# A change to a kernel

A Trainium2 kernel in raw Bass. Each change is traced through the code before it is run; then its result is given, and at the end why.

## The inputs

From the reference program:

~~~python
kernel_name = 'mk_adaln_ffn_d2_seqx_r4_2459a0'
~~~

The reference program's inputs, by name, type and shape:

~~~text
x: float32 [2, 1024, 256]
itok_Sx32_0_1023: int32 [1024, 32]
condB_uprev: float32 [2]
itok_B_0_15: int32 [2]
mask_SxS_bk0: bool [1024, 1024]
mask_Sx32_bk1: bool [1024, 32]
L0_cond_Wq: float32 [256, 256]
L0_cond_bq: float32 [256]
L0_cond_Wk: float32 [256, 256]
L0_cond_bk: float32 [256]
L0_cond_Wv: float32 [256, 256]
L0_cond_bv: float32 [256]
L0_cond_Wo: float32 [256, 256]
L0_cond_bo: float32 [256]
L0_ffn_w1: float32 [256, 1024]
L0_ffn_b1: float32 [1024]
L0_ffn_w2: float32 [1024, 256]
L0_ffn_b2: float32 [256]
L1_cond_fc1_w: float32 [1024, 256]
L1_cond_fc1_b: float32 [1024]
L1_cond_fc2_w: float32 [192, 1024]
L1_cond_fc2_b: float32 [192]
L1_cond_experts_w: float32 [16, 64, 1024]
L1_cond_experts_b: float32 [16, 64]
L1_ffn_router_w: float32 [8, 256]
L1_ffn_expert_weights: float32 [8, 256, 256]
~~~

## The kernel

This version passes the check below. Parts that the changes do not touch are left out, as marked.

~~~python
import concourse.bass as bass
from concourse import mybir
from contextlib import ExitStack
import numpy as np
F32 = mybir.dt.float32
F32R = mybir.dt.float32r
F16 = mybir.dt.float16
BF16 = mybir.dt.bfloat16
I32 = mybir.dt.int32
U8 = mybir.dt.uint8
U32 = mybir.dt.uint32
ALU = mybir.AluOpType
ACT = mybir.ActivationFunctionType
AX = mybir.AxisListType
P = 128
B, S, D, H = 2, 1024, 256, 16
DH = D // H
K_SPARSE = 32
N = B * S
KD = D // P
WIDTH = 1024
KW = WIDTH // P
# ... lines 23 to 25 left out
HG = 4
GROUPS = H // HG
# ... lines 28 to 33 left out
SCALE = 1.0 / 4.0
BIG = 1.0e30
FMAX = 3.0e38
# ... lines 37 to 47 stand in the diff
STEPS = 8
KEY_SETS = FEW_KEYS // 32
EQ_RING = 8
HALF = NQ // 2
FILLS = 2 * UNITS
SLOTS = 3
LEAD, SPLIT = 4, 6
# ... lines 55 to 62 left out
        self.T = keys
# ... lines 64 to 74 left out
def bass_adaln_ffn(nc, io, out):
    ctx = ExitStack()
    with ctx:
        def sb(name, shape, dt, at=ctx):
            return at.enter_context(nc.sbuf_tensor(name, shape, dt))
        def sem(name):
            return ctx.enter_context(nc.semaphore(name))
        cst = sb("cst", [P, C_END], F32)
        ident, headmask, iota8 = cst[:, C_ID:C_ID + P], cst[:, C_HM:C_HM + 8], cst[:, C_E8:C_E8 + 8]
        keyno, sum32 = cst[:, C_KEY:C_KEY + KEY_SETS], cst[:, C_SUM:C_SUM + 32]
        attT = sb("attT", [P, KD, N], F32)
        cols = sb("cols", [P, 20], F32)
# ... lines 87 to 91 left out
        psS = ctx.enter_context(nc.psum_tensor("psS", [P, 2, 512], F32))
        psO = ctx.enter_context(nc.psum_tensor("psO", [P, 2, 512], F32))
        psM = ctx.enter_context(nc.psum_tensor("psM", [P, 2, 512], F32))
# ... lines 95 to 99 left out
        Pr = sb("Pr", [P, 2 * HG, 1024], F32, actx)
# ... lines 101 to 108 left out
        L = {k: sem("ld_" + k) for k in ("cst", "ramp", "x0", "x1", "wqkv", "bqkv", "idx", "entries", "u", "small", "cols", "mask")}
        s = {k: sem(k) for k in ("consts_ready", "idx_ready", "lam_exp", "self_setup", "greatest", "greatest_full",
# ... lines 111 to 127 left out
        def setup_dve(dve):
            dve.wait_ge(L["idx"], 32)
# ... lines 130 to 141 left out
            dve.wait_ge(L["cst"], 16)
            nc.vector.tensor_copy(ident16[:, :], ident).then_inc(s["consts_ready"], 1)
            dve.wait_ge(s["greatest_full"], 1)
            nc.vector.tensor_reduce(flags[0:1, 1:2], psM[0:1, 0, 0:P], AX.X, ALU.max).then_inc(s["self_setup"], 1)
# ... lines 146 to 151 left out
        def setup_tensor(pe):
            pe.wait_ge(s["greatest"], 1)
            pe.wait_ge(L["cst"], 16)
            nc.tensor.transpose(psM[0:1, 0, 0:P], flags[:, 0:1], ident).then_inc(s["greatest_full"], 1)
# ... lines 156 to 162 left out
        def setup_act(act):
            act.wait_ge(L["u"], 16)
            nc.scalar.activation(lam[:, 1, :], lam[:, 0, :], ACT.Exp, scale=-ALPHA).then_inc(s["lam_exp"], 1)
        class Few:
            dense = False
            def __init__(self, at):
                self.s = {k: sem("few_" + k) for k in FEW_SEMS}
# ... lines 170 to 180 left out
                self.OTs = sb("few_OTs", [P, S], F32, at)
# ... lines 182 to 215 left out
            def due(self):
                n_jobs = UNITS * JOBS
                for t in range(-LEAD, n_jobs + LAG + 20):
# ... lines 219 to 225 left out
                    for tt in range(NT):
                        ahead = n + LEAD - tt
# ... lines 228 to 237 left out
                    for half in range(2):
                        after = n - 6 - half
                        if after >= 0 and after % HG == 0 and after // HG < 2 * UNITS:
                            yield f"values{half}", after // HG
                    if n >= 11 and (n - 11) % JOBS == 0 and (n - 11) // JOBS < UNITS:
                        yield "take", (n - 11) // JOBS
                    if n >= 13 and (n - 13) % JOBS == 0 and (n - 13) // JOBS < UNITS:
# ... lines 245 to 250 stand in the diff
                        if n - n_jobs == after:
                            yield "ahead", j
# ... lines 253 to 260 left out
            def query_halves(self, f):
                u, half = divmod(f, 2)
# ... lines 263 to 265 left out
            def misc_order(self):
                order = []
                for what, i in [*self.opening(), *self.due()]:
                    if what == "guard_keys" and i % 2 == 0:
                        order += [("qg_out", i), ("qg_out", i + 1), ("kt_out", i // 2)]
                    if what == "score_keys":
# ... lines 272 to 277 stand in the diff
                        order += [("at_out", 2 * i), ("at_out", 2 * i + 1)]
                return order
            def misc_bank(self, name, i):
                return psM[:, self.bank_of[name, i], :]
            def prepare(self):
                order = self.misc_order()
                self.order = order
                self.bank_of = {key: n % 2 for n, key in enumerate(order)}
            def pool(self, pool):
                nc.gpsimd.memset(self.Qa[:, :, :, :, :].bitcast(F32), 0.0).then_inc(self.s["cleared"], 1)
                nc.gpsimd.memset(self.Ka[:, :, :, :].bitcast(F32), 0.0).then_inc(self.s["cleared"], 1)
                nc.gpsimd.memset(self.KP[:, :, :, :].bitcast(F32), 0.0).then_inc(self.s["cleared"], 1)
                pool.wait_ge(self.s["cleared"], 2)
# ... lines 291 to 298 stand in the diff
                        pool.wait_ge(self.s["kt_out"], i // 2 + 1)
                        if i >= 2:
# ... lines 301 to 306 left out
                    if what == "logs":
                        pool.wait_ge(self.s["log_hi"], 1)
                        nc.gpsimd.tensor_tensor(self.LL[:, :, :], self.logs, self.LH[:, :, :].bitcast(F32),
                                                ALU.subtract).then_inc(self.s["log_lo"], 1)
                    if what == "fill":
                        pool.wait_ge(self.s["q_hi"], i + 1)
                        q, qa = self.query_halves(i)
                        nc.gpsimd.tensor_tensor(qa[:, :, :, 32:48], q, qa[:, :, :, 0:16].bitcast(F32),
                                                ALU.subtract).then_inc(self.s["q_lo"], 1)
                    if what == "split_keys":
                        b, g = divmod(i, GROUPS)
                        for tt in range(NT):
# ... lines 319 to 326 left out
                            nc.gpsimd.tensor_tensor(ka[:, :, 16:32], k, ka[:, :, 0:16].bitcast(F32),
                                                    ALU.subtract).then_inc(self.s["ka_ready"], 1)
            def tensor(self, pe):
                order = self.order
                at = {key: n for n, key in enumerate(order)}
                tiles = list(self.projected_tiles())
# ... lines 333 to 339 stand in the diff
                pe.wait_ge(s["idx_ready"], 1)
                pe.wait_ge(self.s["consts"], 3)
                for what, i in self.opening():
                    if what == "spread":
                        if i >= 2:
                            pe.wait_ge(self.s["bc_out"], i - 1)
                        flat = self.spread_bank(i)[:, :, :].rearrange("p a b -> p (a b)")
# ... lines 347 to 353 left out
                    if what == "project":
                        if i == 0:
                            pe.wait_ge(L["x0"], 16)
                            pe.wait_ge(L["wqkv"], 16)
# ... lines 358 to 361 left out
                        if b and not is_q and tt == 0:
                            pe.wait_ge(L["x1"], 16)
                        w0, w1 = (0, D) if is_q else (D, 3 * D)
# ... lines 365 to 384 left out
                    if what == "turn_counts":
# ... lines 386 to 388 left out
                        flat = psO[:, :, :].rearrange("p a b -> p (a b)")
                        for m in range(HALF):
                            for tt in range(NT):
                                a = m * FEW_KEYS + tt * P
                                q0 = (i * HALF + m) * P
                                mm = nc.tensor.matmul(flat[:, a:a + P], self.W[:, tt, q0:q0 + P], self.identb[:, :],
                                                      start=True, stop=True)
# ... lines 396 to 401 stand in the diff
                            pe.wait_ge(self.s["s_exp"], 2 * JOBS * UNITS)
                        dense_tensor(pe, jobs[i:i + 1])
                    if what == "guard_keys":
                        self.turn_keys(pe, misc, i)
# ... lines 406 to 412 left out
                    if what == "query_rows":
                        pe.wait_ge(self.s["q_lo"], i // 2 + 1)
# ... lines 415 to 502 left out
            def act(self, act):
                act.wait_ge(L["cst"], 16)
                nc.scalar.copy(self.identb[:, :], ident).then_inc(self.s["consts"], 1)
                nc.scalar.copy(self.ident32[:, :], ident).then_inc(self.s["consts"], 1)
                nc.scalar.copy(self.sum16[:, :], sum32).then_inc(self.s["consts"], 1)
                for what, i in [*self.opening(), *self.due()]:
# ... lines 509 to 513 left out
                    if what == "counted":
                        for tt in range(NT):
                            act.wait_ge(self.s["eq_used"], STEPS * NT - NT + 1 + tt)
                            bank = psS if tt else psG
                            nc.scalar.copy(self.W[:, tt, :], bank[:, :, :].rearrange("p a b -> p (a b)")).then_inc(self.s["w_out"], 1)
                    if what == "logs":
# ... lines 520 to 522 left out
                        nc.scalar.copy(self.LH[:, :, :], self.logs).then_inc(self.s["log_hi"], 1)
                    if what == "fill":
                        if i == 0:
                            act.wait_ge(self.s["cleared"], 4)
                            act.wait_ge(self.s["proj_out"], B * (NT + NQ))
                        if i >= SLOTS:
                            act.wait_ge(self.s["qa_full"], (i - SLOTS + 1) * HALF // 2)
# ... lines 530 to 537 stand in the diff
                        attention_hi(act, 0)
                    if what == "ahead":
                        if i == 0:
                            act.wait_ge(self.s["g_scores"], 2 * JOBS * UNITS)
                            act.wait_ge(L["cols"], 16)
                        dense_act(act, jobs[i:i + 1])
                    if what == "guard_keys" and i % 2 == 0:
                        if i >= 4:
                            act.wait_ge(self.s["g_scores"], 2 * JOBS * (i - 2))
                        for k in range(2):
                            act.wait_ge(self.s["qg_full"], i + k + 1)
                            nc.scalar.copy(QG[:, (i // 2) % 2, k * 512:k * 512 + 512],
                                           self.misc_bank("qg_out", i + k)).then_inc(self.s["qg_out"], 1)
# ... lines 551 to 553 left out
                        nc.scalar.copy(self.KT[:, :], self.misc_bank("kt_out", i // 2)[:, 0:FEW_KEYS]).then_inc(self.s["kt_out"], 1)
                    if what == "score_keys":
# ... lines 556 to 564 left out
                        nc.scalar.copy(kp[AUG:P, 1::2, :], ps[AUG:P, :, :]).then_inc(self.s["kp_out"], 1)
                    if what == "query_rows":
# ... lines 567 to 569 left out
                            act.wait_ge(self.s["s_scores"], 2 * JOBS * (u - 1))
                        ps = self.misc_bank("qat_out", i).rearrange("p (a t) -> p a t", t=2 * P)
                        nc.scalar.copy(self.QAT[:, u % 2, :, st * P:st * P + 2 * P], ps).then_inc(self.s["qat_out"], 1)
# ... lines 573 to 578 stand in the diff
                            act.wait_ge(self.s["s_scores"], 2 * i + f + 1)
                            nc.scalar.activation(Pr[:, i % JOBS, 512 * f:512 * f + 512], psS[:, f, :],
                                                 ACT.Exp, scale=SCALE).then_inc(self.s["s_exp"], 1)
                    if what == "take":
# ... lines 583 to 585 left out
                        nc.scalar.copy(self.OTs[:, :], psO[:, :, :].rearrange("p a b -> p (a b)")).then_inc(self.s["ot_out"], 1)
                    if what == "turn":
                        b, half = divmod(i, GROUPS // 2)
                        for k in range(2):
# ... lines 590 to 593 left out
                            nc.scalar.copy(attT[:, half, t0:t0 + 512], self.misc_bank("at_out", n)).then_inc(
                                *((s["attention_done"], 1) if last else (self.s["at_out"], 1)))
            def vector(self, dve):
# ... lines 597 to 600 left out
                def projected(n):
                    dve.wait_ge(self.s["proj_full"], n + 1)
                    if n == 0:
                        dve.wait_ge(L["bqkv"], 16)
# ... lines 605 to 617 left out
                for what, i in self.opening():
# ... lines 619 to 635 left out
                    if what == "logs":
                        dve.wait_ge(self.s["ln_out"], 1)
                        nc.vector.tensor_scalar(self.marks, self.W[:, :, :], 0.0, -BIG, ALU.is_equal,
                                                ALU.mult).then_inc(self.s["none_ready"], 1)
                        dve.wait_ge(self.s["none_ready"], 1)
# ... lines 641 to 650 stand in the diff
                            dve.wait_ge(self.s["qa_full"], (f - SLOTS) * HALF // 2 + st // 2 + 1)
                        if i == 0:
                            dve.wait_ge(self.s["cleared"], 4)
# ... lines 654 to 678 left out
        class Attention:
            def __init__(self, sh, tag, at):
                self.sh = sh
                self.s = {k: sem(k + tag) for k in ATTENTION_SEMS}
# ... lines 683 to 718 left out
            def compare(self, eng, who, m, k, op):
                mine = [j for j in range(K_SPARSE) if self.lister(j) == who]
                e, n = m * len(mine) + mine.index(k), self.RINGS[who]
                if e == 0:
                    eng.wait_ge(L["ramp"], 16)
# ... lines 724 to 834 left out
            def tensor(self, pe):
                sh = self.sh
                log = []
                def misc(kind, n):
                    if len(log) >= 2:
                        pe.wait_ge(self.s[log[-2][0]], log[-2][1] + 1)
                    log.append((kind, n))
                    return psM[:, len(log) % 2, :]
                pe.wait_ge(L["cst"], 16)
                def project(n):
                    if n >= 4:
                        pe.wait_ge(self.s["proj_out"], n - 3)
                    if n < B * sh.NT:
                        b, tt = divmod(n, sh.NT)
                        w0, w1 = D, 3 * D
                    else:
                        b, tt = divmod(n - B * sh.NT, S // P)
                        w0, w1 = 0, D
# ... lines 853 to 859 left out
                for c in range(sh.NC):
# ... lines 861 to 893 left out
                    for what, i in self.due(c):
                        u = i // JOBS
                        if what == "guard_keys":
                            b, g = divmod(i, GROUPS)
                            ug = u0 + i
                            half = ug // 2
# ... lines 900 to 948 left out
                        if what == "score":
# ... lines 950 to 953 left out
                            flat = psS[:, :, :].rearrange("p a b -> p (a b)")
# ... lines 955 to 998 left out
            def act(self, act):
                sh = self.sh
                mi = 0
                def misc():
                    nonlocal mi
                    mi += 1
                    return psM[:, mi % 2, :]
                for c in range(sh.NC):
# ... lines 1007 to 1019 left out
                    for what, i in self.due(c):
# ... lines 1021 to 1032 left out
                        if what == "guard_keys" and i % 2 == 0:
                            ug = u0 + i
                            half = ug // 2
# ... lines 1036 to 1095 left out
                        if what == "turn":
                            hg = u0 // 2 + i
                            b, half = divmod(i, GROUPS // 2)
# ... lines 1099 to 1122 left out
            def vector(self, dve):
# ... lines 1124 to 1137 left out
                def projected(n):
                    dve.wait_ge(self.s["proj_full"], n + 1)
                    if n == 0:
                        dve.wait_ge(L["bqkv"], 16)
# ... lines 1142 to 1230 left out
        with ExitStack() as at:
# ... lines 1232 to 1242 left out
            all_keys = Attention(Shape(S), f"_{S}", at)
        atts = [few_keys, all_keys]
        actx.close()
        class Split:
# ... lines 1247 to 1255 stand in the diff
        hT = Split("hT", [KW, QC])
        fc1 = Split("fc1", [KD, WIDTH])
        x1 = Split("x1", [KD, QC])
# ... lines 1259 to 1267 left out
        gate = sb("gate", [P, 4, 8], F32)
        pw = sb("pw", [P, 4], F32)
# ... lines 1270 to 1276 stand in the diff
        def flat(w, n0, n):
            out = []
            for part in (w.hi, w.lo):
                a = part[:]
                if len(a.shape) == 3:
                    a = a.rearrange("p a b -> p (a b)")
                elif len(a.shape) == 4:
                    a = a.rearrange("p a b c -> p (a b c)")
# ... lines 1285 to 1294 stand in the diff
        for b in range(B):
            late.append(("Wc", flat(WcB, b * 1024, 1024), [("fc2b", b)]))
        for h in range(KD * NE * D // 1024):
# ... lines 1298 to 1304 stand in the diff
            stage_loads[i % 2] += 16 * (2 if loads[0][0] == "fc2b" else 1)
# ... lines 1306 to 1312 stand in the diff
                if loads[0] == "fc2b":
                    st = st.rearrange("p (k o) -> p k o", o=P)
                    sp.dma_start(st[:, :, 0:P - PART], io["fc2b"]).then_inc(LD[f"ld_stage{i % 2}"], 16)
                    sp.dma_start(st[:, :, P - PART:P], io["experts"][:, bass.ds(eid[loads[1]], 1), :, :].rearrange(
                        "p a k o -> p (a k) o")).then_inc(LD[f"ld_stage{i % 2}"], 16)
                else:
                    sp.dma_start(st[:, 0:loads[2]], io[loads[0]][:, loads[1]:loads[1] + loads[2]]).then_inc(
                        LD[f"ld_stage{i % 2}"], 16)
        def split_hi(act, which):
            for i in which:
                act.wait_ge(LD[f"ld_stage{i % 2}"], load_values[i])
                hi = pieces[i][1][0]
                nc.scalar.copy(hi, staged[:, i % 2, 0:hi.shape[1]]).then_inc(LD["w_hi"], 1)
        def split_lo(engine, eng, which):
            for i in which:
                eng.wait_ge(LD["w_hi"], i + 1)
                hi, lo = pieces[i][1]
                engine.tensor_tensor(lo, staged[:, i % 2, 0:hi.shape[1]], hi.bitcast(F32),
# ... lines 1331 to 1349 stand in the diff
                    yield from jobs_of("h", c, range(KW // 2), "act")
                if c:
                    yield from jobs_of("router", c - 1, range(1), "dve")
                if c < CHUNKS:
                    yield from jobs_of("h", c, range(KW // 2, KW), "act")
                if c:
                    yield from jobs_of("experts", c - 1, range(behind), "dve")
                if c < CHUNKS:
                    yield from jobs_of("y", c, range(KD), "dve")
# ... lines 1359 to 1377 stand in the diff
            nc.tensor.matmul(ps, w[0], a[1], start=start, stop=False)
            nc.tensor.matmul(ps, w[1], a[0], start=False, stop=False)
            return nc.tensor.matmul(ps, w[0], a[0], start=False, stop=stop)
        def parts(t, *at):
            return t.hi[at], t.lo[at]
        ALL = slice(None)
        def dense_tensor(pe, part):
            def bank(e, n):
                if n >= 4:
                    pe.wait_ge(d["a_out" if e == "act" else "v_out"], n - 3)
                return (ABANK if e == "act" else VBANK)[n % 4]
            whole = set()
            def weights(name):
                if name not in whole:
                    whole.add(name)
                    for st in range(2):
                        pe.wait_ge(LD[f"w_lo{st}"], (ready_at[name] + 1 - st) // 2)
# ... lines 1395 to 1410 stand in the diff
                        pe.wait_ge(d["parts"], split_no["h", c, k])
                        mm = mm3(ps, parts(w2, ALL, k, cols_), parts(hT, ALL, k, ALL), k == 0, k == KW - 1)
                if stage == "gelu":
                    weights("fc1")
                    pe.wait_ge(d["parts"], split_no["y", c, KD - 1])
                    for k in range(KD):
                        mm = mm3(ps, parts(fc1, ALL, k, cols_), parts(x1, ALL, k, ALL), k == 0, k == KD - 1)
                if stage == "c":
                    weights("Wc")
                    for k in range(KW):
                        pe.wait_ge(d["parts"], split_no["gelu", c, k])
                        w = parts(WcA, ALL, k, ALL) if i == 0 else parts(WcB, ALL, c * QC // S, k, ALL)
                        mm = mm3(ps, w, parts(hT, ALL, k, ALL), k == 0, k == KW - 1)
                if stage == "router":
                    if c == 0:
                        pe.wait_ge(d["parts"], split_no["h", 0, 0])
                        pe.wait_ge(d["rw_ready"], 1)
                    pe.wait_ge(d["parts"], split_no["c", c, KD - 1])
                    for t in range(TT):
                        o = ps[:, t * 2 * NE:(t + 1) * 2 * NE]
                        for k in range(KD):
                            hi, lo = parts(cT, ALL, k, slice(t * P, t * P + P))
                            nc.tensor.matmul(o, hi, rw[:, k, :, :].rearrange("p a e -> p (a e)"), start=(k == 0), stop=False)
                            mm = nc.tensor.matmul(o[:, 0:NE], lo, rw[:, k, 0, :], start=False, stop=(k == KD - 1))
                if stage == "experts":
                    weights("ew")
                    t, j = divmod(i, 5)
                    if j == 0:
                        for k in range(KD):
                            mm = nc.tensor.transpose(ps[:, k * P:k * P + P], x1T[:, k, t * P:t * P + P], ident)
                    else:
                        for k in range(KD):
                            mm = mm3(ps, parts(cT, ALL, k, slice(t * P, t * P + P)),
                                     parts(ew, ALL, k, slice((j - 1) * 512, j * 512)), k == 0, k == KD - 1)
                mm.then_inc(d["a_full" if e == "act" else "v_full"], 1)
        LATE_AT = (("h", 2), ("h", 3), ("h", 5), ("h", 6), ("y", 0), ("y", 0), ("gelu", 1), ("gelu", 4), ("c", 0))
# ... lines 1447 to 1455 stand in the diff
                if stage == "y":
                    split_hi(act, late_at(stage, c, i))
                if (stage, c, i) == ("y", 0, 0) or stage == "gelu" and i == 2 and 0 < c < CHUNKS - 1:
# ... lines 1459 to 1463 left out
                    continue
                act.wait_ge(d["a_full"], n + 1)
# ... lines 1466 to 1474 stand in the diff
                    nc.scalar.activation(v, ps, ACT.Gelu, bias=f1b[:, i:i + 1]).then_inc(d["a_out"], 1)
                    split_hi(act, late_at(stage, c, i))
                if stage == "c":
                    if c == 0 and i == 0:
                        act.wait_ge(L["small"], 16 * 6)
                    nc.scalar.activation(v, ps, ACT.Identity,
                                         bias=cbias[:, c * QC // S, i:i + 1]).then_inc(d["a_out"], 1)
                    split_hi(act, late_at(stage, c, i))
# ... lines 1483 to 1489 stand in the diff
            split_lo(nc.gpsimd, pool, [i for i, at in zip(LATE, LATE_AT) if i % 2 == 0 and at[0] in ("h", "y")])
            attention_lo(pool, 1)
            split_lo(nc.gpsimd, pool, [i for i, at in zip(LATE, LATE_AT) if i % 2 == 0 and at[0] in ("gelu", "c")])
            for c in range(2, CHUNKS):
                attention_lo(pool, c)
        def dense_vector(dve, part, links):
# ... lines 1496 to 1501 left out
            def split(tile, v, at):
                link(nc.vector.tensor_copy(tile.hi[at], v))
                settle()
                nc.vector.tensor_tensor(tile.lo[at], v, tile.hi[at].bitcast(F32), ALU.subtract).then_inc(d["parts"], 1)
            for stage, c, i, e, n in part:
                at = (ALL, i, ALL)
                if (stage, c, i) == ("y", 0, 0):
                    dve.wait_ge(LD["ld_rw"], 16)
                    link(nc.vector.tensor_copy(rw[:, :, 0, :], rw_in[:, :, :]))
                    settle()
                    nc.vector.tensor_tensor(rw[:, :, 1, :], rw_in[:, :, :], rw[:, :, 0, :].bitcast(F32),
                                            ALU.subtract).then_inc(d["rw_ready"], 1)
# ... lines 1514 to 1523 stand in the diff
                        split(hT, v, at)
                    if stage == "gelu":
                        if i == 0:
# ... lines 1527 to 1536 stand in the diff
                ps = VBANK[n % 4]
                split_lo(nc.vector, dve, [k for k in late_at(stage, c, i) if k % 2])
                dve.wait_ge(d["v_full"], n + 1)
                if stage == "y":
                    if i == 0:
                        dve.wait_ge(LD["ld_residual"], 16 * (c + 1))
                        if c:
                            dve.wait_ge(d["a_full"], number["gelu", c - 1, KW - 1] + 1)
                            dve.wait_ge(d["v_full"], number["experts", c - 1, TT * 5 - 5] + 1)
                    nc.vector.scalar_tensor_tensor(x1T[:, i, :], ps, b2[:, i:i + 1], x1T[:, i, :],
                                                   ALU.add, ALU.add).then_inc(d["v_out"], 1)
                    dve.wait_ge(d["v_out"], n + 1)
                    split(x1, x1T[:, i, :], at)
                if stage == "router":
# ... lines 1551 to 1555 left out
                    nc.vector.tensor_tensor(lg[:, :, :], both[:, :, 0, :], lg[:, :, :], ALU.add).then_inc(d["v_out"], 1)
                    dve.wait_ge(d["v_out"], n + 1)
# ... lines 1558 to 1562 left out
                    nc.vector.tensor_tensor(dl[:, :, :], lg[:, :, :], top[:, :, 0:1].to_broadcast([P, TT, NE]),
                                            ALU.subtract).then_inc(d["rt_sub"], 1)
# ... lines 1565 to 1597 left out
                if stage == "experts":
                    t, j = divmod(i, 5)
                    k = c * TT + t
                    if j == 0:
# ... lines 1602 to 1604 left out
                        ins.then_inc(d["v_out"], 1)
                        dve.wait_ge(d["v_out"], n + 1)
                    else:
# ... lines 1608 to 1611 left out
                        nc.vector.scalar_tensor_tensor(y[:, k % 2, :], ps[:, D:2 * D], gate[:, t, e0 + 1:e0 + 2],
                                                       y[:, k % 2, :], ALU.mult, ALU.add).then_inc(d["v_out"], 1)
                        dve.wait_ge(d["v_out"], n + 1)
        block = ctx.enter_context(nc.Block())
        @block.sync
        def _(sp):
            sp.dma_start(idx4[:, :], io["idx4"]).then_inc(L["idx"], 16)
            sp.dma_start(msk4[:, :], io["msk4"]).then_inc(L["idx"], 16)
            sp.dma_start(lam[:, 0, :], io["u"]).then_inc(L["u"], 16)
            sp.dma_start(cst[:, :], io["consts"]).then_inc(L["cst"], 16)
            sp.dma_start(wqkv, io["wqkv"]).then_inc(L["wqkv"], 16)
            sp.dma_start(bqkv, io["bqkv"]).then_inc(L["bqkv"], 16)
            for b in range(B):
                sp.dma_start(xT[:, :, b * S:(b + 1) * S], io["xT"][:, :, b * S:(b + 1) * S]).then_inc(L[f"x{b}"], 16)
            sp.dma_start(small[:, 0:2], io["expert_id"]).then_inc(L["small"], 16)
            sp.dma_start(cols[:, :], io["cols"]).then_inc(L["cols"], 16)
            sp.wait_ge(L["small"], 16)
            eid = [sp.value_load(small[0:1, b:b + 1], min_val=0, max_val=15) for b in range(B)]
            for b in range(B):
                sp.dma_start(cbias[:, b, 0:1], io["cshared"][:, 0:1], allow_slow_non_contiguous=True).then_inc(L["small"], 16)
                sp.dma_start(cbias[0:64, b, 1:2], io["cshared"][0:64, 1:2], allow_slow_non_contiguous=True).then_inc(L["small"], 16)
            for b in range(B):
                sp.dma_start(cbias[64:128, b, 1:2],
# ... lines 1635 to 1640 stand in the diff
                sp.dma_start(idm[:, :, :], io["idm"]).then_inc(L["entries"], 16)
                sp.dma_start(iota16[:, :], io["ramp"]).then_inc(L["ramp"], 16)
                for c in range(att.sh.NC):
                    if c:
                        sp.wait_ge(att.s["bias_exp"], B * c)
# ... lines 1646 to 1651 stand in the diff
            sp.wait_ge(s["attention_done"], 1)
            sp.dma_start(rw_in[:, :, :], io["rw"]).then_inc(LD["ld_rw"], 16)
            sp.dma_start(x1T[:, :, :], io["xT"][:, :, 0:QC]).then_inc(LD["ld_residual"], 16)
            load_pieces(sp, LATE[2:], eid)
            k = 0
            for stage, c, i, e, n in jobs:
                if stage == "experts" and i == TT * 5 - 5 and c + 1 < CHUNKS:
                    sp.wait_ge(d["v_full"], n + 1)
                    sp.dma_start(x1T[:, :, :], io["xT"][:, :, (c + 1) * QC:(c + 2) * QC]).then_inc(LD["ld_residual"], 16)
                if stage == "experts" and i % 5 == 4:
                    sp.wait_ge(d["v_out"], n + 1)
                    t0 = (c * TT + i // 5) * P
                    sp.dma_start(out[t0:t0 + P, :], y[:, k % 2, :]).then_inc(d[f"stored{k % 2}"], 16)
                    k += 1
            for i in range(2):
                sp.wait_ge(d[f"stored{i}"], 16 * (k // 2))
        @block.gpsimd
        def _(pool):
            def work(att):
                att.pool(pool)
# ... lines 1672 to 1677 stand in the diff
        @block.tensor
        def _(pe):
            setup_tensor(pe)
            def work(att):
# ... lines 1682 to 1687 stand in the diff
        @block.scalar
        def _(act):
            setup_act(act)
            def work(att):
                att.act(act)
# ... lines 1693 to 1698 stand in the diff
                act.wait_ge(s["attention_done"], 1)
                dense_act(act, jobs[len(AHEAD_AT):])
            either(act, work)
        @block.vector
        def _(dve):
            setup_dve(dve)
# ... lines 1705 to 1715 stand in the diff
    c = np.zeros((P, C_END), np.float32)
    p = np.arange(P)
    c[:, C_ID:C_ID + P] = np.eye(P, dtype=np.float32)
# ... lines 1719 to 1723 left out
def kernel(x, itok_Sx32_0_1023, condB_uprev, itok_B_0_15, mask_SxS_bk0, mask_Sx32_bk1, L0_cond_Wq, L0_cond_bq,
# ... lines 1725 to 1729 left out
    def rows(a):
        a = np.asarray(a)
        return np.ascontiguousarray(a.reshape(a.shape[0] // P, P, -1).transpose(1, 0, 2))
# ... lines 1733 to 1740 left out
    A = np.asarray
    fc2b = np.zeros((2, P), np.float32)
    fc2b.reshape(-1)[0:SHARED] = A(L1_cond_fc2_b)
    arrays = {
# ... lines 1745 to 1752 left out
        "idm": np.ascontiguousarray(A(mask_Sx32_bk1).view(np.int32).reshape(S // P, P, K_SPARSE // 4).transpose(1, 0, 2)),
        "u": spread(condB_uprev),
        "expert_id": np.ascontiguousarray(A(itok_B_0_15).reshape(1, B)),
        "cols": np.ascontiguousarray(np.concatenate(
# ... lines 1757 to 1764 stand in the diff
        "fc2a": np.ascontiguousarray(rows(A(L1_cond_fc2_w).T)[:, :, 0:P]).reshape(P, -1),
        "fc2b": np.ascontiguousarray(rows(A(L1_cond_fc2_w).T)[:, :, P:SHARED]),
        "experts": np.ascontiguousarray(A(L1_cond_experts_w).transpose(2, 0, 1).reshape(KW, P, 16, PART).transpose(1, 2, 0, 3)),
        "rw": rows(A(L1_ffn_router_w).T),
# ... lines 1769 to 1771 left out
    io = {k: nc.dram_tensor(k + "_dram", v.shape, mybir.dt.from_np(v.dtype), kind="ExternalInput").ap()
# ... lines 1773 to 1777 left out
~~~

## The check

Each version is built for the chip and then run in the instruction-level simulator with its race detector on. The run must end, and the outputs must be finite and agree with the reference within bounds. A version can fail by a data race, a semaphore race, a deadlock, NaN or inf, wrong values, a read of memory that it has not written, or a refusal by the build. The simulator fills memory that was never written with NaN and refuses most reads of bytes that still belong to an earlier tile.

## Change 1, to the kernel above

~~~diff
--- before.py
+++ after.py
@@ -37,11 +37,13 @@
 QC = 512
 CHUNKS = N // QC
 UNITS = B * GROUPS
+FUSED = 5
 JOBS = 8
 OF_POOL = (3, 8, 13, 18, 23, 28)
 OF_ACT = (4, 10, 16, 22, 27)
 NUMBER = {"_pool": len(OF_POOL), "_act": len(OF_ACT), "_dve": K_SPARSE - len(OF_POOL) - len(OF_ACT)}
-AHEAD_AT = (1, 1, 4, 6)
+AHEAD_AT = (1, 2, 4)
+FUSED_AT = (0, 1, 3, 5, 7)
 LAG = 12
 C_ID, C_HM, C_E8, C_KEY, C_SUM, C_END = 0, 128, 136, 144, 152, 184
 NT, NQ = FEW_KEYS // P, S // P
@@ -245,6 +247,9 @@
                         yield "norm", (n - 13) // JOBS
                     if n >= 23 and (n - 23) % (2 * JOBS) == 0 and (n - 23) // (2 * JOBS) < UNITS // 2:
                         yield "turn", (n - 23) // (2 * JOBS)
+                    for j in range(FUSED):
+                        if t == FUSED_AT[j]:
+                            yield "fuse", j
                     if t == n_jobs - 4:
                         yield "first_input", 0
                     for j, after in enumerate(AHEAD_AT):
@@ -272,6 +277,8 @@
                         order.append(("kp_out", i))
                     if what == "query_rows":
                         order.append(("qat_out", i))
+                    if what == "fuse":
+                        order.append(("fuse_out", i))
                     if what == "norm":
                         order += [("on_out", 2 * i), ("on_out", 2 * i + 1)]
                     if what == "turn":
@@ -291,8 +298,10 @@
                 nc.gpsimd.memset(self.Ka[:, :, :, 48:49].bitcast(F32), 1.0).then_inc(self.s["cleared"], 1)
                 pool.wait_ge(self.s["cleared"], 4)
                 for what, i in [*self.opening(), *self.due()]:
-                    if what == "guard" and i % JOBS == 6 and i // JOBS < len(EARLY):
-                        split_lo(nc.gpsimd, pool, EARLY[i // JOBS:i // JOBS + 1])
+                    if what == "guard" and i % JOBS == 6 and 1 <= i // JOBS <= len(EARLY):
+                        split_lo(nc.gpsimd, pool, EARLY[i // JOBS - 1:i // JOBS])
+                    if what == "fuse" and i < FUSED - 1:
+                        fuse_lo(pool, i)
                     if what == "first_input":
                         attention_lo(pool, 0)
                     if what == "guard_keys":
@@ -333,7 +342,8 @@
                 def misc(name, i):
                     n = at[name, i]
                     if n >= 2:
-                        pe.wait_ge(self.s[order[n - 2][0]], order[n - 2][1] + 1)
+                        before, k = order[n - 2]
+                        pe.wait_ge((d if before == "fuse_out" else self.s)[before], k + 1)
                     return self.misc_bank(name, i)
                 PROJ = [psO[:, 0, :], psO[:, 1, :], psM[:, 0, :], psM[:, 1, :]]
                 pe.wait_ge(s["consts_ready"], 1)
@@ -396,6 +406,8 @@
                         mm.then_inc(self.s["turned_full"], 1)
                 for what, i in self.due():
                     u = i // JOBS
+                    if what == "fuse":
+                        fuse_tensor(pe, i, misc("fuse_out", i))
                     if what == "ahead":
                         if i == 0:
                             pe.wait_ge(self.s["g_max"], 2 * JOBS * UNITS)
@@ -530,8 +542,10 @@
                         q, qa = self.query_halves(i)
                         nc.scalar.copy(qa[:, :, :, 0:16], q)
                         nc.scalar.copy(qa[:, :, :, 16:32], q).then_inc(self.s["q_hi"], 1)
-                    if what == "guard" and i % JOBS == 4 and i // JOBS < len(EARLY):
-                        split_hi(act, EARLY[i // JOBS:i // JOBS + 1])
+                    if what == "fuse":
+                        fuse_act(act, i, self.misc_bank("fuse_out", i))
+                    if what == "guard" and i % JOBS == 4 and 1 <= i // JOBS <= len(EARLY):
+                        split_hi(act, EARLY[i // JOBS - 1:i // JOBS])
                     if what == "first_input":
                         act.wait_ge(self.s["at_out"], 2 * 2)
                         act.wait_ge(self.s["q_lo"], FILLS)
@@ -573,6 +587,7 @@
                     if what == "score":
                         if i == 0:
                             act.wait_ge(self.s["log_lo"], 1)
+                            act.wait_ge(d["fused"], FUSED - 1)
                         if i >= JOBS:
                             act.wait_ge(self.s["pv_done"], (i - JOBS) // HG + 1)
                         for f in range(2):
@@ -641,10 +656,6 @@
                         nc.vector.scalar_tensor_tensor(self.logs, self.logs, 1.0 / SCALE, self.marks, ALU.mult,
                                                        ALU.add).then_inc(self.s["log_ready"], 1)
                 for what, i in self.due():
-                    if what == "ahead" and i < KD:
-                        if i == 0:
-                            dve.wait_ge(self.s["q_lo"], FILLS)
-                        dense_vector(dve, jobs[i:i + 1], i)
                     if what == "guard":
                         f, st = divmod(i, HALF)
                         if f >= SLOTS and st % 2 == 0:
@@ -1247,9 +1258,9 @@
             def __init__(self, name, shape, at=ctx):
                 self.hi = sb(name + "_hi", [P] + shape, F32R, at)
                 self.lo = sb(name + "_lo", [P] + shape, F32R, at)
+        aT = Split("aT", [KD, QC])
+        V = sb("V", [P, 3, QC], F32)
         cT = Split("cT", [KD, QC])
-        aoT = Split("aoT", [KD, QC])
-        V = sb("V", [P, 3, QC], F32)
         WcB = Split("WcB", [B, KW, P])
         ew = Split("ew", [KD, NE * D])
         WcA = Split("WcA", [KW, P])
@@ -1270,7 +1281,8 @@
         y = sb("y", [P, 2, D], F32)
         if nc.sbuf_base < attention_end:
             sb("gap", [P, (attention_end - nc.sbuf_base + 3) // 4], F32)
-        Wo = Split("Wo", [KD, D])
+        Wo = sb("Wo", [P, KD, D], F32)
+        b1 = sb("b1", [P, KW], F32)
         w1 = Split("w1", [KD, WIDTH])
         w2 = Split("w2", [KW, D])
         staged = sb("staged", [P, 2, 1024], F32)
@@ -1285,10 +1297,8 @@
                 out.append(a[:, n0:n0 + n])
             return out
         early, late = [], []
-        early.append(("Wo", flat(Wo, 0, 512), [("WoT", 0, 512)]))
-        for name, w in (("w1", w1), ("w2", w2)):
-            for h in range(2):
-                early.append((name, flat(w, h * 1024, 1024), [(name, h * 1024, 1024)]))
+        for h in range(2):
+            early.append(("w2", flat(w2, h * 1024, 1024), [("w2", h * 1024, 1024)]))
         for h in range(2):
             late.append(("fc1", flat(fc1, h * 1024, 1024), [("fc1", h * 1024, 1024)]))
         late.append(("Wc", flat(WcA, 0, 1024), [("fc2a", 0, 1024)]))
@@ -1298,7 +1308,7 @@
             late.append(("ew", flat(ew, h * 1024, 1024), [("ew", h * 1024, 1024)]))
         pieces = early + late
         ready_at = {name: i + 1 for i, (name, _, _) in enumerate(pieces)}
-        LD = {k: sem(k) for k in ("ld_stage0", "ld_stage1", "w_hi", "w_lo0", "w_lo1", "ld_rw", "ld_residual")}
+        LD = {k: sem(k) for k in ("ld_wo", "ld_w1", "ld_stage0", "ld_stage1", "w_hi", "w_lo0", "w_lo1", "ld_rw", "ld_residual")}
         stage_loads = [0, 0]
         load_values = []
         for i, (_, _, loads) in enumerate(pieces):
@@ -1306,7 +1316,9 @@
             load_values.append(stage_loads[i % 2])
         def load_pieces(sp, which, eid):
             for i in which:
-                if i >= 2:
+                if i < 2:
+                    sp.wait_ge(d["fuse_full"], FUSED)
+                else:
                     sp.wait_ge(LD[f"w_lo{i % 2}"], i // 2)
                 st = staged[:, i % 2, :]
                 name, loads = pieces[i][0], pieces[i][2][0]
@@ -1331,19 +1343,53 @@
                                      ALU.subtract).then_inc(LD[f"w_lo{i % 2}"], 1)
         EARLY, LATE = range(len(early)), range(len(early), len(pieces))
         d = {k: sem(k) for k in (
-            "a_full", "a_out", "v_full", "v_out", "parts", "at_hi", "at_lo",
+            "fuse_full", "fuse_out", "fuse_hi", "fused", "a_full", "a_out", "v_full", "v_out", "parts", "at_hi", "at_lo",
             "rt_exp", "rt_sub", "rw_ready", "self_dense", "stored0", "stored1")}
         TT = QC // P
         ABANK = RING
         VBANK = [psO[:, 0, :], psO[:, 1, :], psM[:, 0, :], psM[:, 1, :]]
-        bo, b1, b2, f1b = cols[:, 0:2], cols[:, 2:10], cols[:, 10:12], cols[:, 12:20]
+        bo, b1_in, b2, f1b = cols[:, 0:2], cols[:, 2:10], cols[:, 10:12], cols[:, 12:20]
+        def load_fused(sp):
+            sp.dma_start(Wo[:, :, :], io["Wo"]).then_inc(LD["ld_wo"], 16)
+            sp.dma_start(staged[:, :, :], io["w1"]).then_inc(LD["ld_w1"], 16)
+        def fused_part(i):
+            k, half = divmod(i, 2)
+            return slice(k * P, k * P + P), (ALL, k, slice(512 * half, 512 * half + 512)), slice(512 * half, 512 * half + 512)
+        def fuse_tensor(pe, i, ps):
+            if i == 0:
+                pe.wait_ge(LD["ld_wo"], 16)
+                pe.wait_ge(LD["ld_w1"], 16)
+            if i < FUSED - 1:
+                rows_, _, cols_ = fused_part(i)
+                for o in range(KD):
+                    mm = nc.tensor.matmul(ps, Wo[:, o, rows_], staged[:, o, cols_], start=(o == 0), stop=(o == KD - 1))
+            else:
+                pe.wait_ge(L["cols"], 16)
+                nc.tensor.matmul(ps[:, 0:KW], ident, b1_in, start=True, stop=False)
+                for k in range(KW):
+                    for o in range(KD):
+                        mm = nc.tensor.matmul(ps[:, k:k + 1], staged[:, o, k * P:k * P + P], bo[:, o:o + 1],
+                                              start=False, stop=(k == KW - 1 and o == KD - 1))
+            mm.then_inc(d["fuse_full"], 1)
+        def fuse_act(act, i, ps):
+            act.wait_ge(d["fuse_full"], i + 1)
+            if i < FUSED - 1:
+                whole = Pr[:, 2 + i, 0:512]
+                nc.scalar.copy(whole, ps).then_inc(d["fuse_out"], 1)
+                act.wait_ge(d["fuse_out"], i + 1)
+                nc.scalar.copy(w1.hi[fused_part(i)[1]], whole).then_inc(d["fuse_hi"], 1)
+            else:
+                nc.scalar.copy(b1[:, :], ps[:, 0:KW]).then_inc(d["fuse_out"], 1)
+        def fuse_lo(pool, i):
+            pool.wait_ge(d["fuse_hi"], i + 1)
+            w = fused_part(i)[1]
+            nc.gpsimd.tensor_tensor(w1.lo[w], Pr[:, 2 + i, 0:512], w1.hi[w].bitcast(F32), ALU.subtract).then_inc(d["fused"], 1)
         def dense_jobs():
             n = {"act": 0, "dve": 0}
             def jobs_of(stage, c, which, eng):
                 for i in which:
                     yield stage, c, i, eng, n[eng]
                     n[eng] += 1
-            yield from jobs_of("ao", 0, range(KD), "act")
             behind = TT * 5 - 4
             for c in range(CHUNKS + 1):
                 if c < CHUNKS:
@@ -1359,19 +1405,15 @@
                 now = TT * 5 if c + 1 < CHUNKS or c == CHUNKS else behind + 2
                 if c:
                     yield from jobs_of("experts", c - 1, range(behind, now), "dve")
-                if c == 0:
-                    yield from jobs_of("ao", 1, range(1), "act")
                 if c < CHUNKS:
                     yield from jobs_of("gelu", c, range(KW), "act")
                     if c:
                         yield from jobs_of("experts", c - 1, range(now, TT * 5), "dve")
-                    if c + 1 < CHUNKS:
-                        yield from jobs_of("ao", c + 1, range(c == 0, KD), "act")
                     yield from jobs_of("c", c, range(KD), "act")
         jobs = list(dense_jobs())
         split_no = {}
         for stage, c, i, e, n in jobs:
-            if stage in ("ao", "h", "y", "gelu", "c"):
+            if stage in ("h", "y", "gelu", "c"):
                 split_no[stage, c, i] = len(split_no) + 1
         number = {(stage, c, i): n for stage, c, i, e, n in jobs}
         def mm3(ps, w, a, start, stop):
@@ -1395,16 +1437,12 @@
             for stage, c, i, e, n in part:
                 ps = bank(e, n)
                 cols_ = slice(i * P, i * P + P)
-                if stage == "ao":
-                    weights("Wo")
+                if stage == "h":
+                    if n == 0:
+                        pe.wait_ge(d["fused"], FUSED - 1)
                     pe.wait_ge(d["at_lo"], c + 1)
                     for k in range(KD):
-                        mm = mm3(ps, parts(Wo, ALL, k, cols_), parts(cT, ALL, k, ALL), k == 0, k == KD - 1)
-                if stage == "h":
-                    weights("w1")
-                    pe.wait_ge(d["parts"], split_no["ao", c, KD - 1])
-                    for k in range(KD):
-                        mm = mm3(ps, parts(w1, ALL, k, cols_), parts(aoT, ALL, k, ALL), k == 0, k == KD - 1)
+                        mm = mm3(ps, parts(w1, ALL, k, cols_), parts(aT, ALL, k, ALL), k == 0, k == KD - 1)
                 if stage == "y":
                     weights("w2")
                     for k in range(KW):
@@ -1447,9 +1485,9 @@
         def late_at(stage, c, i):
             return [LATE[k] for k, at in enumerate(LATE_AT) if c == 0 and at == (stage, i)]
         def attention_hi(act, c):
-            if c >= 2:
-                act.wait_ge(d["v_full"], number["experts", c - 2, TT * 5 - 1] + 1)
-            nc.scalar.copy(cT.hi[:, :, :], attT[:, :, c * QC:(c + 1) * QC]).then_inc(d["at_hi"], 1)
+            if c:
+                act.wait_ge(d["a_full"], number["h", c - 1, KW - 1] + 1)
+            nc.scalar.copy(aT.hi[:, :, :], attT[:, :, c * QC:(c + 1) * QC]).then_inc(d["at_hi"], 1)
         def dense_act(act, part):
             for stage, c, i, e, n in part:
                 ps = ABANK[n % 4]
@@ -1466,9 +1504,9 @@
                 if n >= 3:
                     act.wait_ge(d["parts"], split_of_act[n - 3])
                 v = V[:, n % 3, :]
-                if stage == "ao":
-                    nc.scalar.activation(v, ps, ACT.Identity, bias=bo[:, i:i + 1]).then_inc(d["a_out"], 1)
                 if stage == "h":
+                    if n == 0:
+                        act.wait_ge(d["fuse_out"], FUSED)
                     nc.scalar.activation(v, ps, ACT.Relu, bias=b1[:, i:i + 1]).then_inc(d["a_out"], 1)
                     split_hi(act, late_at(stage, c, i))
                 if stage == "gelu":
@@ -1483,7 +1521,7 @@
         split_of_act = [split_no[stage, c, i] for stage, c, i, e, n in jobs if e == "act"]
         def attention_lo(pool, c):
             pool.wait_ge(d["at_hi"], c + 1)
-            nc.gpsimd.tensor_tensor(cT.lo[:, :, :], attT[:, :, c * QC:(c + 1) * QC], cT.hi[:, :, :].bitcast(F32),
+            nc.gpsimd.tensor_tensor(aT.lo[:, :, :], attT[:, :, c * QC:(c + 1) * QC], aT.hi[:, :, :].bitcast(F32),
                                     ALU.subtract).then_inc(d["at_lo"], 1)
         def dense_pool(pool):
             pool.wait_ge(s["attention_done"], 1)
@@ -1514,10 +1552,6 @@
                 if e == "act":
                     dve.wait_ge(d["a_out"], n + 1)
                     v = V[:, n % 3, :]
-                    if stage == "ao":
-                        if c and i == 0:
-                            dve.wait_ge(d["a_full"], number["h", c - 1, KW - 1] + 1)
-                        split(aoT, v, at)
                     if stage == "h":
                         if c and i == 0:
                             dve.wait_ge(d["a_full"], number["c", c - 1, KD - 1] + 1)
@@ -1527,10 +1561,8 @@
                             dve.wait_ge(d["v_full"], number["y", c, KD - 1] + 1)
                         split(hT, v, at)
                     if stage == "c":
-                        if i == 0:
-                            dve.wait_ge(d["a_full"], number["ao", min(c + 1, CHUNKS - 1), KD - 1] + 1)
-                            if c:
-                                dve.wait_ge(d["v_full"], number["experts", c - 1, TT * 5 - 1] + 1)
+                        if i == 0 and c:
+                            dve.wait_ge(d["v_full"], number["experts", c - 1, TT * 5 - 1] + 1)
                         split(cT, v, at)
                     split_lo(nc.vector, dve, [k for k in late_at(stage, c, i) if k % 2])
                     continue
@@ -1635,6 +1667,7 @@
                              io["eb"][bass.ds(eid[b], 1), :].rearrange("a p -> p a"), allow_slow_non_contiguous=True).then_inc(L["small"], 16)
             def loads(att):
                 if not att.dense:
+                    load_fused(sp)
                     load_pieces(sp, EARLY, eid)
                     return
                 sp.dma_start(idx, io["idx"]).then_inc(L["entries"], 16)
@@ -1646,6 +1679,7 @@
                     sp.dma_start(att.maskT[:, :].rearrange("p (t q) -> p t q", q=att.sh.SQ // 4),
                                  io["maskT"][:, :, c * att.sh.SQ // 4:(c + 1) * att.sh.SQ // 4]).then_inc(L["mask"], 16)
                 sp.wait_ge(s["attention_done"], 1)
+                load_fused(sp)
                 load_pieces(sp, EARLY, eid)
             either(sp, loads)
             load_pieces(sp, LATE[0:2], eid)
@@ -1672,6 +1706,8 @@
                 if att.dense:
                     pool.wait_ge(s["attention_done"], 1)
                     attention_lo(pool, 0)
+                    for i in range(FUSED - 1):
+                        fuse_lo(pool, i)
                     split_lo(nc.gpsimd, pool, EARLY)
                 dense_pool(pool)
             either(pool, work)
@@ -1682,6 +1718,10 @@
                 att.tensor(pe)
                 pe.wait_ge(s["attention_done"], 1)
                 if att.dense:
+                    for i in range(FUSED):
+                        if i >= 2:
+                            pe.wait_ge(d["fuse_out"], i - 1)
+                        fuse_tensor(pe, i, psM[:, i % 2, :])
                     dense_tensor(pe, jobs[0:len(AHEAD_AT)])
                 dense_tensor(pe, jobs[len(AHEAD_AT):])
             either(pe, work)
@@ -1693,6 +1733,8 @@
                 if att.dense:
                     act.wait_ge(s["attention_done"], 1)
                     attention_hi(act, 0)
+                    for i in range(FUSED):
+                        fuse_act(act, i, psM[:, i % 2, :])
                     split_hi(act, EARLY)
                     act.wait_ge(L["cols"], 16)
                     dense_act(act, jobs[0:len(AHEAD_AT)])
@@ -1705,11 +1747,8 @@
             def work(att):
                 att.vector(dve)
                 dve.wait_ge(s["attention_done"], 1)
-                if att.dense:
-                    for i in range(KD):
-                        dense_vector(dve, jobs[i:i + 1], i)
                 dve.wait_ge(L["cols"], 16)
-                dense_vector(dve, jobs[KD:], KD)
+                dense_vector(dve, jobs, 0)
             either(dve, work)
 _OUT = "out_dram"
 def _consts():
@@ -1757,8 +1796,8 @@
             [column(L0_cond_bo), column(L0_ffn_b1), column(L0_ffn_b2), column(L1_cond_fc1_b)], axis=1)),
         "cshared": np.ascontiguousarray(fc2b.T),
         "eb": A(L1_cond_experts_b),
-        "WoT": rows(A(L0_cond_Wo).T).reshape(P, -1),
-        "w1": rows(L0_ffn_w1).reshape(P, -1),
+        "Wo": rows(L0_cond_Wo),
+        "w1": rows(L0_ffn_w1),
         "maskT": rows(np.ascontiguousarray(A(mask_SxS_bk0).T).view(np.int32)),
         "w2": rows(L0_ffn_w2).reshape(P, -1),
         "fc1": rows(A(L1_cond_fc1_w).T).reshape(P, -1),
~~~

### Trace

1. Hunks in order.
 - Constants: FUSED=5, AHEAD_AT becomes (1,2,4), FUSED_AT=(0,1,3,5,7).
 - `due` and `misc_order`: a "fuse" event and `("fuse_out", i)` keys, on the psM banks.
 - Pool and ACT: the EARLY splits move to units 1 and 2, and `fuse_lo`/`fuse_act` appear.
 - PE `misc`: picks `d` or `self.s`. PE gains "fuse".
 - ACT score 0: waits `fused` >= 4. DVE loses its "ahead" branch.
 - Buffers: aT, V, cT replace cT, aoT, V. Wo is plain F32, and b1 is new.
 - Pieces: w2 only in `early`. LD gains `ld_wo` and `ld_w1`. `load_pieces` waits `fuse_full` for i<2.
 - The fuse helpers and `d` semaphores appear, the ao jobs go, and h reads w1 and aT.
 - `attention_hi` gets a new wait. The c stage loses the ao wait.
 - SP, Pool, PE, ACT and DVE main blocks: the fused work on the dense path, and one DVE call from job 0.
 - Host: "Wo" and "w1" arrays.

2. Arithmetic. The old path gave ao[m] = sum over k of Wo[m,k] a[k] + bo, then h = w1^T ao + b1. `rows(L0_cond_Wo)` puts Wo[o*128+p, k] at [p,o,k]. The matmul with `Wo[:, o, rows_]` stationary and `staged[:, o, cols_]` moving gives W[k,n] = sum over o of Wo[o,k] w1[o,n]. `fused_part(0..3)` gives (k,half) = (0,0),(0,1),(1,0),(1,1), so all of w1 [2,1024] is covered. The output is 512 fp32, one bank. The values agree algebraically.

3. Bias group. The ident matmul with `start=True` writes columns 0:8 and sets their bits. The 16 one-column matmuls with start=False then add. The Trainium skill's PSUM page says a matmul without first_mm accumulates where the bit is set. No second start falls inside the group, so the sum is b1 + w1^T bo.

4. Loads. `io["w1"]` is now [128,2,1024], the shape of `staged`; Wo is [128,2,256]. Each has its own semaphore at 16, awaited at i=0; `cols` is awaited at i=4. Does a w2 load overwrite w1 too early? Pieces 0 and 1 wait `fuse_full` >= 5, the last matmul's increment.

5. psM rotation. `misc_order` and PE walk the same `due()`, so the fuse key has its place in the order. PE waits for entry n-2 by `d["fuse_out"]` >= k+1; ACT increments that by one per fuse. On the dense path, i=2 waits fuse_out>=1, i=4 waits 3. ACT and PE visit fuse at the same event position, so no cross wait shows.

6. Score wait against ACT's own order. ACT at score 0 waits `fused` >= 4, which needs ACT's fuse 3 at t=5. If score 0 came at t=0, ACT would block itself. The definition of n is left out, but the loop end n_jobs+LAG+20 and the last turn at n=71 fit n=t-LAG, putting score 0 at t=12, after t=7. This is an inference from printed bounds.

7. Pr scratch. Fuse i writes `Pr[:, 2+i, 0:512]`, slots 2 to 5. ACT waits its own fuse_out before reading it back; Pool waits fuse_hi. Scores overwrite Pr only after fused>=4, which closes Pool's reads. Earlier contents of Pr depend on left-out alias lines; ACT's log step has already passed by then. On the dense path, V is written only after PE's h0, which waits fused>=4.

8. w1 and b1 readers. PE h with n=0 waits fused>=4. Each Pool subtract waited fuse_hi, so hi is complete as well. ACT h0 waits fuse_out>=5 before reading b1. Both names have writers on both paths.

9. Moved buffers. Per partition, aT takes 8 KiB, V 6 KiB, cT 8 KiB: 22 KiB as before. aT sits on old cT, so `first_input` writes the old addresses. V now covers bytes 8 to 14 KiB, formerly aoT. aoT was written early too, after q_lo>=FILLS; ACT still makes that wait in `first_input`, and g_scores in ahead 0. cT's moved range is written only at stage c, after attention_done. Wo shrinks by 2 KiB and b1 adds 32 bytes, so space falls.

10. V without DVE. ACT's slot wait begins at n>=3. Ahead has jobs n=0,1,2, so DVE need not run before attention_done. With four ahead jobs ACT would have waited on `parts` too early; three fits. The third job keeps position 4 and index 2.

11. Stage h2 now runs ahead, and its `late_at` contains ("h",2): does `split_hi` now write fc1 early? Yes. LATE[0] is piece 2, so ACT writes `fc1.hi` at n=68, before attention_done, where formerly it came after. fc1 is allocated below the gap and can overlap attention buffers. By n=68 ACT has passed its last take at n=67, where its own OTs copy follows the value products. Norm at n=69 and turn at n=71 remain. Whether fc1.hi lies on OTs or norm buffers depends on left-out allocations. Low halves stay after attention_done: piece 2 is even, so it belongs to `dense_pool`. This stays the main exposure.

12. Piece parity. LATE is now 2..10. Pool takes 2,4,6, then `attention_lo(1)`, then 8,10; DVE takes 3,5,7,9. Piece 3's load waits w_lo1>=1 (early piece 1), piece 4 waits w_lo0>=2 (Pool, piece 2), piece 5 waits w_lo1>=2 (DVE at h3). For `weights`: w2 needs 1 and 1, fc1 2 and 2, Wc 4 and 3, ew 6 and 5. Each count matches the pieces of that parity. The early ones split at guards 12/14 and 20/22, after the fuses. No cycle appears.

13. aT reuse. `attention_hi(c)` waits a_full past h(c-1,7), so all reads of aT are over before hi is rewritten, and lo follows at_hi. The calls sit at y(0,0) and in gelu of c=1,2, where ACT already passed that h job. PE h waits at_lo>=c+1. The removed ao waits guarded aoT and the shared cT; cT now keeps only the experts wait, which covers its readers.

14. DVE count. `split_no` drops ao, and `dense_vector(dve, jobs, 0)` starts its links at zero in one call. VBANK's psM use comes after hT parts, which follow ACT's fuse_out 5 wait.

15. Weighing. No printed line shows a certain fault. The riskiest access is the early `fc1.hi` write of step 11: no printed line fully closes it, and a race with the last norm or turn is the possible failure. For the new scratch, `act.wait_ge(d["fused"], FUSED - 1)` closes it. The forecast is a pass, with a data race next.

Verdict before the run: it passes the check (chance of passing: 62 in 100).

### Result

The version failed with a data race.

~~~text
RaceCondition: Single-core race (core 0)
WRITE(fc1_hi) without proper synchronization with prior op READ(few_OTs) which is PE instruction #1220, but this WRITE is only synchronized with PE instructions through #1212.
Prior Instruction I-4425 :  PE Matmult out=[dt.float32@psM_set+384:[[1024, 128], [1, 128]]] in=[dt.float32@cst_set:[[184, 128], [1, 128]], dt.float32@few_OTs_set+896:[[1024, 128], [1, 128]]] start_tensor_calc=True stop_tensor_calc=True is_transpose=True tile_size=(128, 128) tile_position=(0, 0)  update:S[few_on_full]++1
Current Instruction I-16325 : ACT TensorCopy wait:S[ld_stage0]>=32 out=[dt.float32r@fc1_hi_set:[[2048, 128], [1, 1024]]] in=[dt.float32@staged_set:[[2048, 128], [1, 1024]]]  update:S[w_hi]++1
~~~

## Trying a fix

Step 11 found it: `fc1_hi` at ahead job h2 overwrites `few_OTs`; PE transpose #1220 still reads them, and ACT is ordered only through #1212. The write must follow `attention_done`. Moving piece 2 to h3, first job after that wait, supplies this and keeps `AHEAD_AT`.

~~~diff
--- before.py
+++ after.py
@@ -1482,5 +1482,5 @@
                                      parts(ew, ALL, k, slice((j - 1) * 512, j * 512)), k == 0, k == KD - 1)
                 mm.then_inc(d["a_full" if e == "act" else "v_full"], 1)
-        LATE_AT = (("h", 2), ("h", 3), ("h", 5), ("h", 6), ("y", 0), ("y", 0), ("gelu", 1), ("gelu", 4), ("c", 0))
+        LATE_AT = (("h", 3), ("h", 3), ("h", 5), ("h", 6), ("y", 0), ("y", 0), ("gelu", 1), ("gelu", 4), ("c", 0))
         def late_at(stage, c, i):
             return [LATE[k] for k, at in enumerate(LATE_AT) if c == 0 and at == (stage, i)]
~~~

With three ahead jobs, h3 is n=3, so ACT reaches both fc1 copies after `attention_done`. Piece order 2, 3 and the `w_hi` counts stay; both loads are issued before SP's own wait, Pool still takes piece 2 and DVE piece 3. No space changes. The remaining risk is a later fault in the reused aT, V or cT ranges that this race hid, which weighs little against a pass. Chance of passing: 84 in 100.

The patched version passed the check.

The run confirms that ordering piece 2's high copy behind `attention_done` clears the race, in the simulator and not on a chip. This cures the fault. It gives up the early high copy of `fc1`'s first half, which the kernel before the change also made after `attention_done`; the three ahead jobs stay. Another place is `AHEAD_AT`: without its third entry h2, and the copy with it, would run after `attention_done`, but h2 would no longer be an ahead job.

The try's "must follow `attention_done`" is stricter than the report, which asks only for an order behind PE's reads of `few_OTs`. That `attention_done` comes after those reads rests partly on the left-out lines of `norm` and `turn`; the printed order in `due()`, with the last norm at n=69 and the last turn at n=71, and the passing run agree with it.

## Why change 1 failed

A write into reused bytes needs an order behind every access to those bytes through the old tile, on whichever engine. Here the uncovered access is a transpose of the last `norm` on PE, issued after h2, so ACT's wait for h2's matmuls cannot cover it. Before the change h2 was outside the ahead jobs, behind ACT's `act.wait_ge(s["attention_done"], 1)`. On a chip the result can be wrong too: the Trainium skill's overview calls unsynchronised access a real hazard.

The trace in hindsight. Step 11 found the write and its time, then left it at "Whether fc1.hi lies on OTs or norm buffers depends on left-out allocations". Step 15 named a race with the last norm or turn as the possible failure, yet forecast a pass.

Printed code gave enough to weigh that higher. `fc1` is allocated after `actx.close()` and before `sb("gap", ...)`, which pads to `attention_end`. Wo, w1, w2 and `staged`, used during attention, stand after the gap, so `fc1` was placed where attention buffers may still live.

Step 11 took comfort in ACT being past the last take, whose copy fills OTs. It listed the later `norm` as remaining but did not follow it onto PE. Step 10 did not weigh the `late_at` hook that the third ahead job carries; step 11 caught that.

To carry over. When a job list loses entries and a prefix of it runs early, list which job now crosses the barrier and every side effect keyed to that job. Check each destination against the overlay boundary, and look for accesses to the old bytes that the job's waits do not cover, among them those that another engine issues later.
